# A change to a kernel

A Trainium2 kernel in Tile for eight cores. Each change is traced through the code before it is run; then its result is given, and at the end why.

## The reference

~~~python
import numpy as np
import jax
import jax.numpy as jnp
def _softmax(x, axis=-1):
    return jax.nn.softmax(x, axis=axis)
def _gelu(x):
    return jax.nn.gelu(x, approximate=True)
def _silu(x):
    return jax.nn.silu(x)
def _sigmoid(x):
    return jax.nn.sigmoid(x)
def _layernorm(x, axis=-1, eps=1e-05):
    m = jnp.mean(x, axis=axis, keepdims=True)
    v = jnp.var(x, axis=axis, keepdims=True)
    return (x - m) / jnp.sqrt(v + eps)
def _scatter_add(tgt, idx, src, axis=0):
    return tgt.at[idx].add(src)
def _segment_sum(src, seg, n):
    return jax.ops.segment_sum(src, seg, n)
kernel_name = 'mk_sandwich_d1_jaxref_r8_e9c993'
def setup_float32(seed: int=0):
    np.random.seed(seed)
    _w = jnp.asarray
    def _L0_attn_setup():
        import jax, jax.numpy as jnp
        import numpy as np
        B, T, C = (2, 256, 128)
        LAT = 32
        N_HEAD = 16
        HEAD_DIM = C // N_HEAD
        SCALE = 1.0 / np.sqrt(HEAD_DIM).astype(np.float32)
        key = jax.random.key(0)
        ks = jax.random.split(key, 9)
        s_in = 0.02
        return {'x': jax.random.normal(ks[0], (B, T, C), dtype=jnp.float32), 'wq_lat': jax.random.normal(ks[1], (C, LAT), dtype=jnp.float32) * s_in, 'wk_lat': jax.random.normal(ks[2], (C, LAT), dtype=jnp.float32) * s_in, 'wv_lat': jax.random.normal(ks[3], (C, LAT), dtype=jnp.float32) * s_in, 'wq_heads': jax.random.normal(ks[4], (LAT, C), dtype=jnp.float32) * s_in, 'wk_heads': jax.random.normal(ks[5], (LAT, C), dtype=jnp.float32) * s_in, 'wv_heads': jax.random.normal(ks[6], (LAT, C), dtype=jnp.float32) * s_in, 'w_proj': jax.random.normal(ks[7], (C, C), dtype=jnp.float32) * s_in, 'b_proj': jnp.zeros((C,), dtype=jnp.float32)}
    _L0_attn_in = _L0_attn_setup()
    def _L0_ffn_setup():
        import jax, jax.numpy as jnp
        import numpy as np
        D = 128
        E = 12
        HS = 2 * D
        HR = 3 * D
        TAU = 1.5
        def _geglu(h):
            a, g = jnp.split(h, 2, axis=-1)
            return a * jax.nn.gelu(g, approximate=False)
        key = jax.random.key(0)
        ks = jax.random.split(key, 12)
        def xavier(k, shape):
            fan_in, fan_out = (shape[-2], shape[-1])
            lim = jnp.sqrt(6.0 / (fan_in + fan_out))
            return jax.random.uniform(k, shape, jnp.float32, -lim, lim)
        x = jax.random.normal(ks[0], (2, 128, D), jnp.float32)
        Ws1 = xavier(ks[1], (D, 2 * HS))
        bs1 = jnp.zeros((2 * HS,), jnp.float32)
        Ws2 = xavier(ks[2], (HS, D))
        bs2 = jnp.zeros((D,), jnp.float32)
        We1 = xavier(ks[3], (E, D, 2 * HR))
        be1 = jnp.zeros((E, 2 * HR), jnp.float32)
        We2 = xavier(ks[4], (E, HR, D))
        be2 = jnp.zeros((E, D), jnp.float32)
        Wr = xavier(ks[5], (D, E))
        br = jnp.zeros((E,), jnp.float32)
        return {'x': x, 'Ws1': Ws1, 'bs1': bs1, 'Ws2': Ws2, 'bs2': bs2, 'We1': We1, 'be1': be1, 'We2': We2, 'be2': be2, 'Wr': Wr, 'br': br}
    _L0_ffn_in = _L0_ffn_setup()
    _d = {'L0_attn_x': _L0_attn_in['x'], 'L0_attn_wq_lat': _L0_attn_in['wq_lat'], 'L0_attn_wk_lat': _L0_attn_in['wk_lat'], 'L0_attn_wv_lat': _L0_attn_in['wv_lat'], 'L0_attn_wq_heads': _L0_attn_in['wq_heads'], 'L0_attn_wk_heads': _L0_attn_in['wk_heads'], 'L0_attn_wv_heads': _L0_attn_in['wv_heads'], 'L0_attn_w_proj': _L0_attn_in['w_proj'], 'L0_attn_b_proj': _L0_attn_in['b_proj'], 'L0_ffn_Ws1': _L0_ffn_in['Ws1'], 'L0_ffn_bs1': _L0_ffn_in['bs1'], 'L0_ffn_Ws2': _L0_ffn_in['Ws2'], 'L0_ffn_bs2': _L0_ffn_in['bs2'], 'L0_ffn_We1': _L0_ffn_in['We1'], 'L0_ffn_be1': _L0_ffn_in['be1'], 'L0_ffn_We2': _L0_ffn_in['We2'], 'L0_ffn_be2': _L0_ffn_in['be2'], 'L0_ffn_Wr': _L0_ffn_in['Wr'], 'L0_ffn_br': _L0_ffn_in['br']}
    _x0 = _d['L0_attn_x']
    _d['L0_attn_x'] = jax.random.normal(jax.random.fold_in(jax.random.key(0), 1), (16, 512, 128), dtype=_x0.dtype)
    del _x0
    return _d
def reference_float32(L0_attn_x, L0_attn_wq_lat, L0_attn_wk_lat, L0_attn_wv_lat, L0_attn_wq_heads, L0_attn_wk_heads, L0_attn_wv_heads, L0_attn_w_proj, L0_attn_b_proj, L0_ffn_Ws1, L0_ffn_bs1, L0_ffn_Ws2, L0_ffn_bs2, L0_ffn_We1, L0_ffn_be1, L0_ffn_We2, L0_ffn_be2, L0_ffn_Wr, L0_ffn_br):
    def _L0_attn_ref(x, wq_lat, wk_lat, wv_lat, wq_heads, wk_heads, wv_heads, w_proj, b_proj):
        import jax, jax.numpy as jnp
        import numpy as np
        B, T, C = (2, 256, 128)
        LAT = 32
        N_HEAD = 16
        HEAD_DIM = C // N_HEAD
        SCALE = 1.0 / np.sqrt(HEAD_DIM).astype(np.float32)
        Bx, Tx, Cx = x.shape
        q = x @ wq_lat @ wq_heads
        k = x @ wk_lat @ wk_heads
        v = x @ wv_lat @ wv_heads
        q = q.reshape(Bx, Tx, N_HEAD, HEAD_DIM).transpose(0, 2, 1, 3)
        k = k.reshape(Bx, Tx, N_HEAD, HEAD_DIM).transpose(0, 2, 1, 3)
        v = v.reshape(Bx, Tx, N_HEAD, HEAD_DIM).transpose(0, 2, 1, 3)
        att = jnp.einsum('bhqd,bhkd->bhqk', q, k) * SCALE
        causal = jnp.tril(jnp.ones((Tx, Tx), dtype=bool))
        att = jnp.where(causal[None, None], att, -jnp.inf)
        att = jax.nn.softmax(att, axis=-1)
        y = jnp.einsum('bhqk,bhkd->bhqd', att, v)
        y = y.transpose(0, 2, 1, 3).reshape(Bx, Tx, Cx)
        return y @ w_proj + b_proj
    def _L0_ffn_ref(x, Ws1, bs1, Ws2, bs2, We1, be1, We2, be2, Wr, br):
        import jax, jax.numpy as jnp
        import numpy as np
        D = 128
        E = 12
        HS = 2 * D
        HR = 3 * D
        TAU = 1.5
        def _geglu(h):
            a, g = jnp.split(h, 2, axis=-1)
            return a * jax.nn.gelu(g, approximate=False)
        B, T, Dm = x.shape
        xf = x.reshape(-1, Dm)
        ys = _geglu(xf @ Ws1 + bs1) @ Ws2 + bs2
        logits = (xf @ Wr + br) / TAU
        top_val, top_idx = jax.lax.top_k(logits, 2)
        top_w = jax.nn.softmax(top_val, axis=-1)
        onehot = jax.nn.one_hot(top_idx, E, dtype=x.dtype)
        w = jnp.einsum('nke,nk->ne', onehot, top_w)
        h = jnp.einsum('nd,edh->enh', xf, We1) + be1[:, None, :]
        act = _geglu(h)
        yE = jnp.einsum('enh,ehd->end', act, We2) + be2[:, None, :]
        yr = jnp.einsum('end,ne->nd', yE, w)
        return (ys + yr).reshape(B, T, Dm)
    x = L0_attn_x
    x = x + _layernorm(_L0_attn_ref(_layernorm(x, axis=-1), L0_attn_wq_lat, L0_attn_wk_lat, L0_attn_wv_lat, L0_attn_wq_heads, L0_attn_wk_heads, L0_attn_wv_heads, L0_attn_w_proj, L0_attn_b_proj), axis=-1)
    x = x + _layernorm(_L0_ffn_ref(_layernorm(x, axis=-1), L0_ffn_Ws1, L0_ffn_bs1, L0_ffn_Ws2, L0_ffn_bs2, L0_ffn_We1, L0_ffn_be1, L0_ffn_We2, L0_ffn_be2, L0_ffn_Wr, L0_ffn_br), axis=-1)
    return x
_drawn_inputs = setup_float32
def setup_float32(seed=0):
    import zlib
    import numpy as np
    out = dict(_drawn_inputs(seed))
    spreads = {'L0_attn_b_proj': (0.0, 0.1),
     'L0_ffn_bs1': (0.0, 0.1),
     'L0_ffn_bs2': (0.0, 0.1),
     'L0_ffn_be1': (0.0, 0.1),
     'L0_ffn_be2': (0.0, 0.1),
     'L0_ffn_br': (0.0, 0.1)}
    factors = {'L0_attn_wq_lat': 8.0,
     'L0_attn_wk_lat': 8.0,
     'L0_attn_wv_lat': 4.041,
     'L0_attn_wq_heads': 8.0,
     'L0_attn_wk_heads': 8.0,
     'L0_attn_wv_heads': 3.88,
     'L0_attn_w_proj': 3.796}
    for name, (base, spread) in spreads.items():
        noise = np.random.default_rng([zlib.crc32(name.encode()), seed]).standard_normal(out[name].shape)
        drawn = base * np.exp(spread * noise) if base else spread * noise
        out[name] = jnp.asarray(drawn.astype(out[name].dtype))
    for name, factor in factors.items():
        out[name] = (out[name] * factor).astype(out[name].dtype)
    return out
def setup_inputs():
    return {k: jnp.asarray(v).astype(jnp.bfloat16) for k, v in setup_float32(0).items()}
def reference(**inputs):
    out = reference_float32(**{k: v.astype(jnp.float32) for k, v in inputs.items()})
    return jax.tree.map(lambda v: v.astype(jnp.bfloat16), out)
~~~

## The kernel

This version passes the check below. Parts that the changes do not touch are left out, as marked.

~~~python
# ... lines 1 to 3 stand in the diff
BF = mybir.dt.bfloat16
F16 = mybir.dt.float16
F32 = mybir.dt.float32
U32 = mybir.dt.uint32
I16 = mybir.dt.int16
ACTF = mybir.ActivationFunctionType
ALU = mybir.AluOpType
AX = mybir.AxisListType
LIM = 60.0
RD = 4
NS = 1024
WIN = [min(512, NS // (r + 1)) for r in range(12)]
CAP = [320, 216, 170, 160, 148, 128, 112, 96, 88, 80, 72, 64]
ES = 768 + 384
ET = mybir.EngineType
def input_shard_spec():
    return {"L0_attn_x": (("core_a", "core_b", "hbm"), None, None)}
def kernel(tc, ins, outs):
    nc = tc.nc
    out = outs[0]
    V, G, S, T = nc.vector, nc.gpsimd, nc.scalar, nc.tensor
    SC = 1.0 / (8.0 ** 0.5)
    EPS = 1e-5
    with tc.sbuf_pool(name="const", bufs=1) as cp, tc.sbuf_pool(name="work", bufs=2) as wp, \
            tc.sbuf_pool(name="pp", bufs=5) as ppool, \
            tc.psum_pool(name="ps_m", bufs=2) as ps_m:
        cm_s, cm_y = tc.psum_pool(name="ps_s", bufs=2), tc.psum_pool(name="ps_y", bufs=1)
        ps_s, ps_y = cm_s.__enter__(), cm_y.__enter__()
        S.preload_act_table_set("natural_log_exp_and_others")
        x = cp.tile([128, 8, 128], BF, name="x")
        lat = cp.tile([128, 96], BF, name="lat")
        hd, hdv = cp.tile([64, 128], BF, name="hd"), cp.tile([32, 128], BF, name="hdv")
# ... lines 36 to 51 left out
        wflat = wall[:].rearrange("p e h -> p (e h)")
        wbr = wp.tile([128, 8, 512], BF, name="Pw")[:].rearrange("p a b -> p (a b)")
        wraw, brow = wbr[:, 0:524], wbr[:, 524:1048]
        bra = wp.tile([128, 4, 2, NS], F16, name="Poh", bufs=1)[:].rearrange("p a b c -> p (a b c)").bitcast(BF)
        brs = [bra[:, 2304 * i:2304 * i + 2304] for i in range(3)] + [wp.tile([128, 8, 512], BF, name="Pw")[:].rearrange("p a b -> p (a b)")[:, 0:2304]]
# ... lines 57 to 63 left out
        ws2 = cp.tile([128, 2, 128], BF, name="ws2")
        nc.sync.dma_start(out=ws2[:], in_=ins["L0_ffn_Ws2"][:, :].rearrange("(k p) d -> p k d", p=128))
        b2 = cp.tile([128, 128], BF, name="b2")
        gT = [cp.tile([128, 512], BF, name=f"gT{b}") for b in range(2)]
# ... lines 68 to 70 left out
        identb = cp.tile([128, 128], BF, name="identb")
# ... lines 72 to 74 left out
        mq = cp.tile([128, 8], F32, name="mq")
        epsc = cp.tile([128, 1], F32, name="epsc")
        nhalf = cp.tile([128, 8], F32, name="nhalf")
        onesj = cp.tile([128, 4, 32], BF, name="onesj")
        wpe = cp.tile([128, 128], BF, name="wpe")
        u32 = lambda ap: ap.bitcast(U32)
        vp, xg = [], []
        for b in range(2):
            vp.append(cp.tile([128, 4, 4, 160], BF, name=f"vp{b}"))
            xg.append(cp.tile([128, NS + 512], F16, name=f"xg{b}"))
        man = tc.manual_schedule(engines={ET.PE, ET.Activation, ET.DVE})
        man.__enter__()
        V.memset(onesj[:], 0.0)
        V.memset(wpe[:], 0.0)
        G.memset(ones[:], 1.0)
        G.affine_select(out=identb[:], in_=ones[:], pattern=[[1, 128]], compare_op=ALU.is_equal, fill=0.0, base=0, channel_multiplier=-1)
# ... lines 91 to 95 left out
        V.tensor_copy(out=ident[:], in_=identb[:])
        V.tensor_reduce(out=mq[:], in_=identb[:].rearrange("p (i j d) -> p j i d", i=2, j=8), axis=AX.XY, op=ALU.add)
        def warm(n):
            pm = ps_m.tile([128, 2, 128], F32, name="pm", tag="m")
            for _ in range(n):
                T.matmul(pm[:], lhsT=wpe[:], rhs=wpe[:].unsqueeze(1).broadcast_to([128, 2, 128]), start=True, stop=True)
        iota12 = cp.tile([128, 12], F32, name="iota12")
        iota_s = cp.tile([128, NS], F16, name="iota_s")
        info0 = cp.tile([128, 4], F32, name="info0")
        eoff = cp.tile([128, 12], F32, name="eoff")
        def late_consts():
            G.memset(u32(b2[:]), 0)
            nc.sync.dma_start(out=b2[0:12, :], in_=ins["L0_ffn_be2"][:, :])
            nc.sync.dma_start(out=b2[12:13, :], in_=one(ins["L0_ffn_bs2"][:]))
            G.memset(u32(brow[96:128]), 0)
            G.memset(u32(vp[1][:].rearrange("p a b c -> p (a b c)")), 0)
            G.affine_select(out=tri[:], in_=ones[:], pattern=[[1, 128]], compare_op=ALU.is_gt, fill=0.0, base=0, channel_multiplier=-1)
            G.iota(iota12[:], pattern=[[1, 12]], base=0, channel_multiplier=0, allow_small_or_imprecise_dtypes=True)
            G.iota(iota_s[:], pattern=[[1, NS]], base=0, channel_multiplier=0, allow_small_or_imprecise_dtypes=True)
            G.iota(info0[:], pattern=[[128, 4]], base=0, channel_multiplier=1, allow_small_or_imprecise_dtypes=True)
# ... lines 116 to 121 stand in the diff
                G.memset(u32(gT[b][:]), 0)
                G.memset(u32(xg[b][:, NS:]), 0)
            for i, t_ in enumerate(brs):
                G.memset(u32(t_[96:128]), 0)
                nc.sync.dma_start(out=t_[0:127].rearrange("p (e h) -> p e h", e=3), in_=ins["L0_ffn_We1"][3 * i:3 * i + 3, 127:128, :].rearrange("e p h -> p e h").broadcast_to([127, 3, 768]))
            for k in range(3):
                nc.sync.dma_start(out=wall[:, :, 768 + 128 * k:896 + 128 * k], in_=ins["L0_ffn_We2"][:, 128 * k:128 * k + 128, :].rearrange("e p d -> p e d"))
        def brow_load():
            nc.sync.dma_start(out=brow[0:127, 0:512], in_=ins["L0_ffn_Ws1"][127:128, :].broadcast_to([127, 512]))
            nc.sync.dma_start(out=brow[0:127, 512:524], in_=ins["L0_ffn_Wr"][127:128, :].broadcast_to([127, 12]))
        ws1 = cp.tile([128, 524], F16, name="ws1")
        wall16 = wflat.bitcast(F16).rearrange("p (e h) -> p e h", e=12)
        def fold_weights():
            V.tensor_tensor(out=ws1[:], in0=wraw, in1=brow, op=ALU.subtract)
            yield
            for i in range(4):
                V.tensor_tensor(out=wall16[:, 3 * i:3 * i + 3, 0:768], in0=wall[:, 3 * i:3 * i + 3, 0:768], in1=brs[i].rearrange("p (e h) -> p e h", e=3), op=ALU.subtract)
                yield
        def drain(g):
            for _ in g:
                pass
        def ln_stats(src, n, tag, act=False):
            st = wp.tile([128, n, 6], F32, name="st", tag="st" + tag)
# ... lines 145 to 150 left out
            if act:
                S.activation(out=rs[:], in_=mv[:, :, 1], func=ACTF.Ln, bias=epsc[:])
                S.activation(out=rs[:], in_=rs[:], func=ACTF.Exp, scale=-0.5)
            else:
                V.tensor_scalar(out=rs[:], in0=mv[:, :, 1], scalar1=EPS, scalar2=None, op0=ALU.add)
                G.tensor_tensor(out=rs[:], in0=rs[:], in1=nhalf[:, 0:n], op=ALU.pow)
            return mv, rs
        def normalized(src, mv, rs, xn, t0, n):
            for t in range(n):
                V.tensor_scalar(out=xn[:, t0 + t, :], in0=src(t), scalar1=mv[:, t, 0:1], scalar2=rs[:, t:t + 1], op0=ALU.subtract, op1=ALU.mult)
        mine = cp.tile([128, 8, 128], BF, name="mine")
# ... lines 162 to 166 left out
            pt = ps_m.tile([96, 128], BF, name="pm", tag="m")
# ... lines 168 to 175 left out
        def qkv(b, h, st):
# ... lines 177 to 183 left out
            pT = ps_m.tile([128, 2, 128], F16, name="pm", tag="m")
# ... lines 185 to 194 left out
            pk = ps_m.tile([128, 512], F32, name="pm", tag="m")
            T.matmul(pk[:, 0:256], lhsT=wqkv[:, 128:256], rhs=xT[:], start=True, stop=True)
            pq = ps_m.tile([128, 512], F32, name="pm", tag="m") if first else pk
            q0 = 0 if first else 256
            T.matmul(pq[:, q0:q0 + 256], lhsT=wqkv[:, 0:128], rhs=xT[:], start=True, stop=True)
            qT = wp.tile([128, 512], F16, name="qT", tag="qT")
# ... lines 201 to 205 left out
            pv = ps_m.tile([128, 2, 128], F32, name="pm", tag="m")
# ... lines 207 to 215 left out
        NG, NA = len(GROUPS), 3
# ... lines 217 to 228 left out
        def softexp(b, st, u):
            segs = GROUPS[u // 2]
            P = ppool.tile([128, 2, 512], BF, name="P")
            S.activation(out=P[:], in_=st.pop(("s", u))[:], func=ACTF.Exp, scale=SC)
            kb = segs[0][1]
            v_ = None
            if kb in (1, 3) and len(segs) == 4:
                v_ = P[:].rearrange("p s (a q) -> p s a q", a=4)
                pat = [[0, 2], [0, 4], [1, 128]]
            elif segs[-1][1] == kb:
                v_ = P[:].rearrange("p s (a q) -> p s a q", a=2)[:, :, :, 0:128]
                pat = [[0, 2], [0, 2], [1, 128]]
            if v_ is not None:
                G.affine_select(out=v_, in_=v_, pattern=pat, compare_op=ALU.is_ge, fill=0.0, base=0, channel_multiplier=-1)
            st["p", u] = P
        def pv_mm(b, st, gi, den):
# ... lines 245 to 247 left out
            dst = st["YD", h]
            first = bool(gi in (0, NA) and not den)
            last = bool(gi in (NA - 1, NG - 1) and den)
            Ps = [st["p", 2 * gi], st["p", 2 * gi + 1]]
            for si, (j, kb, co, q0, n) in enumerate(GROUPS[gi]):
                for i in range(4):
                    lh = onesj[:, j, :] if den else vp[b][:, kb, i, 32 * j:32 * j + 32]
                    T.matmul(dst[32 * i:32 * i + 32, den, q0 - 256 * h:q0 - 256 * h + n], lhsT=lh, rhs=Ps[i % 2][:, i // 2, co:co + n],
                             start=(first and si == 0), stop=(last and si == len(GROUPS[gi]) - 1), tile_position=(0, 32 * i), skip_group_check=True)
        def normalize(b, st, h):
            yd = st["YD", h]
            lnd = wp.tile([128, 256], F32, name="lnd", tag="gel", bufs=3)
            rec = wp.tile([128, 256], F32, name="rec")
            S.activation(out=lnd[:], in_=yd[:, 1, :], func=ACTF.Ln)
            S.activation(out=rec[:], in_=lnd[:], func=ACTF.Exp, scale=-1.0)
            if "MT" not in st:
                G.tensor_tensor(out=lnd[:], in0=lnd[:], in1=lnd[:], op=ALU.mult)
                if b + h == 0:
                    G.tensor_scalar(out=okd[:], in0=lnd[:], scalar1=LIM * LIM, scalar2=None, op0=ALU.is_le)
                else:
                    okn = wp.tile([128, 256], BF, name="okn", tag="gel", bufs=3)
                    G.tensor_scalar(out=okn[:], in0=lnd[:], scalar1=LIM * LIM, scalar2=None, op0=ALU.is_le)
                    G.tensor_tensor(out=okd[:], in0=okd[:], in1=okn[:], op=ALU.mult)
# ... lines 271 to 276 stand in the diff
        nslots = cp.tile([1, 2, 13], F32, name="nslots")
        def check_counts(b, regs):
            n = nslots[:, b]
            G.tensor_copy(out=n[:, 0:12], in_=regs[0:1, 1, :])
            d = wp.tile([1, 12], F32, name="dcount")
            G.tensor_tensor(out=d[:], in0=n[:, 1:13], in1=n[:, 0:12], op=ALU.subtract)
            G.tensor_tensor(out=d[:], in0=d[:], in1=caps[:], op=ALU.subtract)
            G.tensor_scalar(out=okc[:, 256 + 12 * b:268 + 12 * b], in0=d[:], scalar1=0.0, scalar2=128.0, op0=ALU.is_le, op1=ALU.mult)
        def unsafe():
            pz = ps_m.tile([1, 256], F32, name="pm", tag="m")
            T.matmul(pz[:], lhsT=ones[:, 0:1], rhs=okd[:], start=True, stop=True)
            V.tensor_copy(out=okc[:, 0:256], in_=pz[:])
            z = wp.tile([1, 2], F32, name="z")
            V.tensor_reduce(out=z[:, 0:1], in_=okc[:], axis=AX.X, op=ALU.min)
            fl = wp.tile([1, 2], I16, name="fl")
            V.tensor_scalar(out=fl[:, 0:1], in0=z[:, 0:1], scalar1=127.5, scalar2=None, op0=ALU.is_lt)
            _, v_ = nc.values_load_multi_w_load_instructions(fl[0:1, 0:1], engines=[ET.PE, ET.Activation, ET.DVE, ET.Pool, ET.SP], min_val=0, max_val=1,
                                                             skip_runtime_bounds_check_because="a comparison")
            return v_[0]
        def row_max(b, st):
            st["MT"] = wp.tile([128, 512], BF, name="MT", tag="qT")
            for qb in range(4):
                M = wp.tile([128, 128], BF, name="M", tag="Rv", bufs=1)
                V.memset(M[:], 0.0)
                for u in range(8):
                    s_ps = ps_s.tile([128, 2, 512], F32, name="s_ps")
                    for s in range(2):
                        hs = slice(64 * s, 64 * s + 64)
                        T.matmul(s_ps[:, s, :], lhsT=st["qm"][hs, u, 128 * qb:128 * qb + 128], rhs=st["kT"][hs, :], start=True, stop=True, tile_position=(64 * s, 0))
                    sc = wp.tile([128, 8, 512], BF, name="Pw")[:, 0:4, :].rearrange("p a b -> p (a b)").bitcast(F32).rearrange("p (s k) -> p s k", s=2)
                    S.copy(out=sc, in_=s_ps[:])
                    G.affine_select(out=sc, in_=sc, pattern=[[0, 2], [-1, 512]], compare_op=ALU.is_ge, fill=-3e38, base=128 * qb, channel_multiplier=1)
                    V.tensor_reduce(out=M[:, 2 * u:2 * u + 2], in_=sc, axis=AX.X, op=ALU.max)
                pt = ps_m.tile([128, 128], BF, name="pm", tag="m")
                T.transpose(pt[:], M[:], identb[:])
                V.tensor_scalar(out=st["MT"][:, 128 * qb:128 * qb + 128], in0=pt[:], scalar1=-1.0, scalar2=None, op0=ALU.mult)
        wproj, bproj = cp.tile([128, 128], F16, name="wproj"), cp.tile([128, 128], F16, name="bproj")
        def center_proj():
            for raw, dst in ((wraw2, wproj), (braw, bproj)):
                m = wp.tile([128, 1], F32, name="cmean", bufs=2)
# ... lines 317 to 319 left out
        def post(b, st, h):
            yT = st["yT", h]
            pa = ps_m.tile([128, 2, 128], F32, name="pm", tag="m")
# ... lines 323 to 325 left out
            if h == 0:
                st["xn2"] = wp.tile([128, 4, 128], F16, name="xn2")
                st["xT2"] = wp.tile([128, 512], F16, name="xT2")
                st["mx"] = wp.tile([128, 4, 8], F32, name="mx")
# ... lines 330 to 340 left out
            xn2, xT2 = st["xn2"], st["xT2"]
# ... lines 342 to 344 left out
            pT = ps_m.tile([128, 2, 128], F16, name="pm", tag="m")
# ... lines 346 to 349 left out
            pl = ps_m.tile([128, 2, 12], F32, name="pm", tag="m")
            for t in range(2):
                c0 = 256 * h + 128 * t
# ... lines 353 to 355 left out
            mx, ix, sel2, sel = st["mx"], st["ix"], st["sel2"], st["sel"]
            for t in range(2):
                V.max(out=mx[:, 2 * h + t, :], in_=lg[:, t, :])
            for t in range(2):
                V.max_index(out=ix[:, 2 * h + t, :], in_max=mx[:, 2 * h + t, :], in_values=lg[:, t, :])
            ixf = wp.tile([128, 2, 2], F32, name="ixf")
            V.tensor_copy(out=ixf[:], in_=ix[:, hs, 0:2].rearrange("p t k -> p k t"))
            V.tensor_tensor(out=sel2[:, :, hs, :], in0=iota12[:].unsqueeze(1).unsqueeze(1).broadcast_to([128, 2, 2, 12]),
                            in1=ixf[:].unsqueeze(3).broadcast_to([128, 2, 2, 12]), op=ALU.is_equal)
            V.tensor_tensor(out=sel[:, hs, :], in0=sel2[:, 0, hs, :], in1=sel2[:, 1, hs, :], op=ALU.add)
        def route(b, st):
            mx, sel2, sel = st["mx"], st["sel2"], st["sel"]
            pc = ps_m.tile([128, 5, 12], F32, name="pm", tag="m")
            for t in range(4):
                T.matmul(pc[:, t + 1:5, :], lhsT=ones[:], rhs=sel[:, t, :].unsqueeze(1).broadcast_to([128, 4 - t, 12]), start=(t == 0), stop=False, skip_group_check=True)
            T.matmul(pc[:, 0:4, :], lhsT=tri[:], rhs=sel[:], start=False, stop=True, skip_group_check=True)
# ... lines 372 to 374 left out
            V.scalar_tensor_tensor(out=key[:], in0=cnt[:, 4, :], scalar=16.0, in1=iota12[:], op0=ALU.mult, op1=ALU.subtract)
# ... lines 376 to 378 left out
            V.tensor_tensor(out=cm[:, 1], in0=cm[:, 0], in1=cnt[:, 4, :].unsqueeze(1).broadcast_to(q12), op=ALU.mult)
            ro = wp.tile([128, 2, 12], F32, name="ro")
            V.tensor_reduce(out=ro[:], in_=cm[:], axis=AX.X, op=ALU.add)
            posE = wp.tile([128, 4, 12], F32, name="posE")
            V.tensor_tensor(out=posE[:], in0=cnt[:, 0:4, :], in1=ro[:, 1, :].unsqueeze(1).broadcast_to([128, 4, 12]), op=ALU.add)
            pp_ = wp.tile([128, 2, 4, 12], F32, name="pp_")
            V.tensor_tensor(out=pp_[:], in0=sel2[:], in1=posE[:].unsqueeze(1).broadcast_to([128, 2, 4, 12]), op=ALU.mult)
            pos = wp.tile([128, 2, 4], F32, name="pos")
            V.tensor_reduce(out=pos[:], in_=pp_[:], axis=AX.X, op=ALU.add)
            st["pos"] = pos
            yield
            R = wp.tile([128, 12, 12], F32, name="R")
            V.tensor_tensor(out=R[:], in0=iota12[:].unsqueeze(2).broadcast_to(q12), in1=ro[:, 0, :].unsqueeze(1).broadcast_to(q12), op=ALU.is_equal)
            Rv = wp.tile([128, 2, 12, 12], F32, name="Rv", bufs=1)
            for k in range(2):
                V.tensor_tensor(out=Rv[:, k], in0=R[:], in1=(ro[:, 1, :] if k else eoff[:]).unsqueeze(1).broadcast_to(q12), op=ALU.mult)
            regs = wp.tile([128, 2, 12], F32, name="regs")
            V.tensor_reduce(out=regs[:], in_=Rv[:], axis=AX.X, op=ALU.add)
            ri = wp.tile([128, 2, 16], I16, name="ri")
            V.tensor_copy(out=ri[:, :, 0:12], in_=regs[:])
            st["ri"] = ri
# ... lines 400 to 411 stand in the diff
            G.memset(gate[:, :, 12:13], 1.0)
            G.tensor_tensor(out=gate[:, :, 0:12], in0=gt2[:, 0], in1=gt2[:, 1], op=ALU.add)
            info = wp.tile([128, 4, 2, 2], F16, name="info")
            for k in range(2):
# ... lines 416 to 427 stand in the diff
                px = ps_m.tile([128, 512], F32, name="pm", tag="m")
# ... lines 429 to 436 stand in the diff
                for t in range(4):
                    for k in range(2):
                        T.matmul(pi[:, blk, :], lhsT=P[:, t, k, 128 * blk:128 * blk + 128], rhs=info[:, t, k, :], start=(t + k == 0), stop=(t == 3 and k == 1))
# ... lines 440 to 471 stand in the diff
            for r in range(RD, 12):
# ... lines 473 to 543 stand in the diff
                G.tensor_tensor(out=nm[:], in0=mv[:, :, 0], in1=rs[:], op=ALU.mult)
                G.tensor_scalar(out=nm[:], in0=nm[:], scalar1=-1.0, scalar2=0.0, op0=ALU.mult, op1=ALU.add)
                for t in range(4):
                    S.activation(out=fin[:, t, :], in_=po[:, t, :], func=ACTF.Identity, scale=rs[:, t:t + 1], bias=nm[:, t:t + 1])
                G.tensor_tensor(out=mine[:, 0:4, :], in0=fin[:], in1=x1[:, 0:4, :], op=ALU.add)
            else:
                for t in range(4):
                    V.tensor_scalar(out=fin[:, t, :], in0=po[:, t, :], scalar1=mv[:, t, 0:1], scalar2=rs[:, t:t + 1], op0=ALU.subtract, op1=ALU.mult)
                V.tensor_tensor(out=mine[:, 4:8, :], in0=fin[:], in1=x1[:, 4:8, :], op=ALU.add)
        st0, st1 = {}, {}
        gens = {"A0": qkv(0, 0, st0), "B0": qkv(0, 1, st0), "A1": qkv(1, 0, st1), "B1": qkv(1, 1, st1),
                "pA0": post(0, st0, 0), "pB0": post(0, st0, 1), "pA1": post(1, st1, 0), "pB1": post(1, st1, 1),
                "r0": route(0, st0), "wv": qkv_weights(2, 3), "r1": route(1, st1), "f": fold_weights(), "d0": dispatch(0, st0)}
        go = lambda *names: [next(gens[n], None) for n in names]
        go("A0")
        warm(11)
        drain(qkv_weights(0, 2))
        go("A0", "A0", "B0", "A0")
        s_mm(0, st0, 0)
        s_mm(0, st0, 1)
        def attn(b, st, s0, nxt=None):
# ... lines 565 to 569 left out
            for u in range(2 * NG):
                hs = hooks.get(s0 + u, ())
                go(*[f for f in hs if isinstance(f, str)])
                softexp(b, st, u)
                for f in hs:
                    if not isinstance(f, str):
                        f()
                ahead(u + 2)
                if u >= 2:
                    pv_mm(b, st, u // 2 - 1, u % 2)
        def last0():
            for den in range(2):
                pv_mm(0, st0, NG - 1, den)
# ... lines 583 to 618 stand in the diff
                with tc.psum_pool(name="ps_s", bufs=2) as ps_s, tc.psum_pool(name="ps_y", bufs=1) as ps_y:
                    row_max(b, st)
                    for u in range(2 * NG):
                        s_mm(b, st, u)
                        softexp(b, st, u)
                        if u % 2:
                            for den in range(2):
                                pv_mm(b, st, u // 2, den)
                    for h in range(2):
                        normalize(b, st, h)
# ... lines 629 to 638 stand in the diff
                cc.remote_dma_broadcast_einops(every[:, b], mine[:, 4 * b:4 * b + 4, :].rearrange("p a c -> p (a c)"), remote_sem=cc.sems[b], repeat="R p f -> S p R f")
            for b in range(2):
                cc.wait_inc(cc.sems[b], 16, acquire=[every[:, b]])
        for b in range(2):
            for h in range(2):
                (nc.sync if h == 0 else nc.scalar).dma_start(out=ofl[b, h], in_=every[:, b, :, 256 * h:256 * h + 256])
~~~

## The check

Each version is built for the chip and then run in the instruction-level simulator with its race detector on. The run must end, and the outputs must be finite and agree with the reference within bounds. A version can fail by a data race, a semaphore race, a deadlock, NaN or inf, wrong values, a read of memory that it has not written, or a refusal by the build. The simulator fills memory that was never written with NaN and refuses most reads of bytes that still belong to an earlier tile. Tile gives a tile its slot at its first write; tiles of one tag take their slots in the order in which the code first writes them, while other ready work may be reordered; a deadlock over slots is found when the kernel is built. The race detector takes semaphore waits and drains, with what follows from them, as order. Queue order serves between TensorE's matmuls and transposes, except in the row-tile case below; on another engine it does not order a compute instruction's write after an earlier compute instruction's read, whatever the distance. It also counts as data races, when nothing orders them, two engines on one PSUM bank and 32-partition quadrant, reads included; two matmuls from different row tiles of one tiling mode into one bank and quadrant; and two Pool instructions in which different Q7 cores both read or both write the same 16 partitions, the cores being counted from each operand's start partition. A wait on an engine's compute instruction covers its earlier compute instructions. Most reads of SBUF or PSUM bytes last written under another tensor's name are refused, padding included.

## Change 1, to the kernel above

~~~diff
--- before.py
+++ after.py
@@ -1,3 +1,4 @@
+import math
 import concourse.bass as bass
 import concourse.tile as tile
 from concourse import mybir
@@ -116,6 +117,8 @@
             G.iota(eoff[:], pattern=[[ES, 12]], base=0, channel_multiplier=0, allow_small_or_imprecise_dtypes=True)
             brow_load()
             G.memset(nslots[:], float(NS))
+            G.memset(ebase[:], math.exp(1 / 1.5))
+            G.memset(mone[:], -1.0)
             for r in range(12):
                 G.memset(caps[:, r:r + 1], float(CAP[r]))
             for b in range(2):
@@ -271,6 +274,7 @@
             yT = wp.tile([128, 256], F16, name="yT")
             V.tensor_tensor(out=yT[:], in0=yd[:, 0, :], in1=rec[:], op=ALU.mult)
             st["yT", h] = yT
+        ebase, mone = cp.tile([128, 4], F32, name="ebase"), cp.tile([128, 4], F32, name="mone")
         okd = cp.tile([128, 256], BF, name="okd")
         okc = cp.tile([1, 280], F32, name="okc")
         caps = cp.tile([1, 12], F32, name="caps")
@@ -400,12 +404,13 @@
             if "MT" not in st:
                 check_counts(b, regs)
             yield
-            dlt = wp.tile([128, 4], F32, name="dlt")
-            V.tensor_tensor(out=dlt[:], in0=mx[:, :, 1], in1=mx[:, :, 0], op=ALU.subtract)
             w2 = wp.tile([128, 2, 4], F32, name="w2")
-            S.activation(out=dlt[:], in_=dlt[:], func=ACTF.Tanh, scale=0.5 / 1.5)
-            G.tensor_scalar(out=w2[:, 0, :], in0=dlt[:], scalar1=-0.5, scalar2=0.5, op0=ALU.mult, op1=ALU.add)
-            G.tensor_scalar(out=w2[:, 1, :], in0=dlt[:], scalar1=0.5, scalar2=0.5, op0=ALU.mult, op1=ALU.add)
+            e_ = wp.tile([128, 4], F32, name="dlt")
+            G.tensor_tensor(out=e_[:], in0=mx[:, :, 1], in1=mx[:, :, 0], op=ALU.subtract)
+            G.tensor_tensor(out=e_[:], in0=ebase[:], in1=e_[:], op=ALU.pow)
+            G.tensor_scalar(out=w2[:, 1, :], in0=e_[:], scalar1=1.0, scalar2=None, op0=ALU.add)
+            G.tensor_tensor(out=w2[:, 0, :], in0=w2[:, 1, :], in1=mone[:], op=ALU.pow)
+            G.tensor_tensor(out=w2[:, 1, :], in0=w2[:, 0, :], in1=e_[:], op=ALU.mult)
             gt2 = wp.tile([128, 2, 4, 12], F32, name="gt2")
             G.tensor_tensor(out=gt2[:], in0=sel2[:], in1=w2[:].unsqueeze(3).broadcast_to([128, 2, 4, 12]), op=ALU.mult)
             gate = wp.tile([128, 4, 13], BF, name="gate")
@@ -416,12 +421,12 @@
                 G.tensor_copy(out=info[:, :, k, 0], in_=info0[:])
                 G.tensor_copy(out=info[:, :, k, 1], in_=w2[:, k, :])
             st["info"], st["gate"] = info, gate
-        def onehots(b, pos):
-            P = wp.tile([128, 4, 2, NS], F16, name="Poh", bufs=1)
+        def onehots(st, h):
+            if h == 0:
+                st["P"] = wp.tile([128, 4, 2, NS], F16, name="Poh", bufs=1)
             for t in range(4):
                 for k in range(2):
-                    V.tensor_scalar(out=P[:, t, k, :], in0=iota_s[:], scalar1=pos[:, k, t:t + 1], scalar2=None, op0=ALU.is_equal)
-            return P
+                    V.tensor_scalar(out=st["P"][:, t, k, 512 * h:512 * h + 512], in0=iota_s[:, 512 * h:512 * h + 512], scalar1=st["pos"][:, k, t:t + 1], scalar2=None, op0=ALU.is_equal)
         def dispatch(b, st):
             P, xn2 = st["P"], st["xn2"]
             for h in range(2):
@@ -429,8 +434,10 @@
                 for t in range(4):
                     for k in range(2):
                         T.matmul(px[:], lhsT=xn2[:, t, :], rhs=P[:, t, k, 512 * h:512 * h + 512], start=(t + k == 0), stop=(t == 3 and k == 1))
-                    yield
-                (V.tensor_copy if h == 0 else S.copy)(out=xg[b][:, 512 * h:512 * h + 512], in_=px[:])
+                    if t < 3:
+                        yield
+                (V.tensor_copy if b == 0 else S.copy)(out=xg[b][:, 512 * h:512 * h + 512], in_=px[:])
+                yield
             info = st["info"]
             pi = ps_m.tile([128, 8, 2], F32, name="pm", tag="m")
             for blk in range(8):
@@ -440,32 +447,12 @@
             sinfo = wp.tile([128, 8, 2], F32, name="sinfo")
             V.tensor_copy(out=sinfo[:], in_=pi[:])
             st["si"] = sinfo
-        def scatter(b, sinfo):
-            Pw = wp.tile([128, 8, 512], BF, name="Pw")
+        def scatter(st):
+            st["Pw"] = wp.tile([128, 8, 512], BF, name="Pw")
             for blk in range(8):
-                V.tensor_scalar(out=Pw[:, blk, :], in0=iota_s[:, 0:512], scalar1=sinfo[:, blk, 0:1], scalar2=sinfo[:, blk, 1:2], op0=ALU.is_equal, op1=ALU.mult)
-            return Pw
-        def geglu(dst, nch, W, wa, wg, rhs, via_act=False):
-            per = max(1, min(nch, 512 // W))
-            for c0 in range(0, nch, per):
-                n = min(per, nch - c0)
-                hg = ps_f.tile([128, 512], F32, name="h", tag="h", bufs=4)
-                ha = ps_f.tile([128, 512], F32, name="h", tag="h", bufs=4)
-                for w_, h_ in ((wg, hg), (wa, ha)):
-                    for c in range(n):
-                        T.matmul(h_[:, W * c:W * c + W], lhsT=w_(c0 + c), rhs=rhs, start=True, stop=True)
-                gel = wp.tile([128, 512], BF, name="gel", bufs=3)
-                S.activation(out=gel[:, 0:n * W], in_=hg[:, 0:n * W], func=ACTF.Gelu)
-                if via_act:
-                    hb = wp.tile([128, 512], BF, name="hb", tag="qT")
-                    S.copy(out=hb[:, 0:n * W], in_=ha[:, 0:n * W])
-                    ha = hb
-                V.tensor_tensor(out=dst[:, c0:c0 + n, 0:W], in0=ha[:, 0:n * W].rearrange("p (c w) -> p c w", c=n),
-                                in1=gel[:, 0:n * W].rearrange("p (c w) -> p c w", c=n), op=ALU.mult)
-        def shared(b, xT2):
-            acts = wp.tile([128, 2, 512], BF, name="acts")
-            geglu(acts, 2, 512, lambda c: ws1[:, 128 * c:128 * c + 128], lambda c: ws1[:, 256 + 128 * c:384 + 128 * c], xT2[:], via_act=(b == 0))
-            return acts
+                V.tensor_scalar(out=st["Pw"][:, blk, :], in0=iota_s[:, 0:512], scalar1=st["si"][:, blk, 0:1], scalar2=st["si"][:, blk, 1:2], op0=ALU.is_equal, op1=ALU.mult)
+                if blk % 2:
+                    yield
         def fetch(b, ri):
             ws = {}
             _, wd = nc.values_load_multi_w_load_instructions(ri[0:1, 0, RD:12], engines=[ET.SP], min_val=0, max_val=11 * ES, skip_runtime_bounds_check_because="argsort of 12 expert counts")
@@ -473,71 +460,96 @@
                 ws[r] = wp.tile([128, ES], BF, name=f"wsort{r}", bufs=1)
                 nc.sync.dma_start(out=ws[r][:], in_=wflat[:, bass.ds(wd[r - RD], ES)])
             return ws
-        def experts(b, st, wsort, acts, cap):
+        def registers(st, rd):
             ri = st["ri"]
-            yg = wp.tile([128, NS + 512], BF, name="yg")
             why = "argsort of 12 expert counts; starts are sums of counts"
-            _, wo = nc.values_load_multi_w_load_instructions(ri[0:1, 0, 0:RD], engines=[ET.PE], min_val=0, max_val=11 * ES, skip_runtime_bounds_check_because=why)
-            _, so = nc.values_load_multi_w_load_instructions(ri[0:1, 1, 0:12], engines=[ET.PE], min_val=0, max_val=NS, skip_runtime_bounds_check_because=why)
-            _, sv = nc.values_load_multi_w_load_instructions(ri[0:1, 1, 0:12], engines=[ET.Activation], min_val=0, max_val=NS, skip_runtime_bounds_check_because=why)
+            _, st["wo"] = nc.values_load_multi_w_load_instructions(ri[0:1, 0, 0:rd], engines=[ET.PE], min_val=0, max_val=11 * ES, skip_runtime_bounds_check_because=why)
+            _, st["so"] = nc.values_load_multi_w_load_instructions(ri[0:1, 1, 0:12], engines=[ET.PE], min_val=0, max_val=NS, skip_runtime_bounds_check_because=why)
+            _, st["sv"] = nc.values_load_multi_w_load_instructions(ri[0:1, 1, 0:12], engines=[ET.Activation], min_val=0, max_val=NS, skip_runtime_bounds_check_because=why)
+        def stream(b, st, ranks, cap, via_act):
             w16 = wflat.bitcast(F16)
-            ups = {}
-            def up(r):
-                act = wp.tile([128, 3, 512], BF, name="act", bufs=3)
-                if r < RD:
-                    w1 = lambda c: w16[:, bass.ds(wo[r] + 128 * c, 128)]
-                    w2_ = lambda c: wflat[:, bass.ds(wo[r] + 768 + 128 * c, 128)]
-                else:
-                    ws_ = wsort[r][:]
-                    w1 = lambda c: ws_.bitcast(F16)[:, 128 * c:128 * c + 128]
-                    w2_ = lambda c: ws_[:, 768 + 128 * c:896 + 128 * c]
-                geglu(act, 3, cap[r], w1, lambda c: w1(3 + c), xg[b][:, bass.ds(so[r], cap[r])], via_act=(b == 0))
-                ups[r] = act, w2_
-            def down(r):
-                act, w2_ = ups.pop(r)
+            todo, downs = [], []
+            def product():
+                dst, c0, n, W, ha, gel, r, last = todo.pop()
+                V.tensor_tensor(out=dst[:, c0:c0 + n, 0:W], in0=ha[:, 0:n * W].rearrange("p (c w) -> p c w", c=n),
+                                in1=gel[:, 0:n * W].rearrange("p (c w) -> p c w", c=n), op=ALU.mult)
+                return [(r, dst)] if last and r >= 0 else []
+            def down(r, act):
                 W = cap[r]
+                w2_ = (lambda c: wflat[:, bass.ds(st["wo"][r] + 768 + 128 * c, 128)]) if r < len(st["wo"]) else (lambda c: st["ws"][r][:, 768 + 128 * c:896 + 128 * c])
                 py = ps_f.tile([128, 512], F32, name="y", tag="y", bufs=2)
                 for c in range(3):
                     T.matmul(py[:, 0:W], lhsT=w2_(c), rhs=act[:, c, 0:W], start=(c == 0), stop=(c == 2))
-                S.copy(out=yg[:, bass.ds(sv[r], W)], in_=py[:, 0:W])
-            cpool = (lambda shape, dt: ps_f.tile(shape, dt, name="y", tag="y", bufs=2)) if b == 0 else (lambda shape, dt: ps_m.tile(shape, dt, name="pm", tag="m"))
-            gate = st["gate"]
+                S.copy(out=st["yg"][:, bass.ds(st["sv"][r], W)], in_=py[:, 0:W])
+                st["down"] = r
+            for r in ranks:
+                if r < 0:
+                    W, nch, rhs = 512, 2, st["xT2"][:]
+                    w1 = lambda c: ws1[:, 128 * c:128 * c + 128]
+                    st["acts"] = dst = wp.tile([128, 2, 512], BF, name="acts")
+                else:
+                    if r == 0:
+                        st["yg"] = wp.tile([128, NS + 512], BF, name="yg")
+                    W, nch, rhs = cap[r], 3, xg[b][:, bass.ds(st["so"][r], cap[r])]
+                    if r < len(st["wo"]):
+                        w1 = lambda c: w16[:, bass.ds(st["wo"][r] + 128 * c, 128)]
+                    else:
+                        w1 = lambda c: st["ws"][r][:].bitcast(F16)[:, 128 * c:128 * c + 128]
+                    dst = wp.tile([128, 3, 512], BF, name="act", bufs=3)
+                per = max(1, min(nch, 512 // W))
+                for c0 in range(0, nch, per):
+                    n = min(per, nch - c0)
+                    hg = ps_f.tile([128, 512], F32, name="h", tag="h", bufs=4)
+                    ha = ps_f.tile([128, 512], F32, name="h", tag="h", bufs=4)
+                    for o, h_ in ((nch, hg), (0, ha)):
+                        for c in range(n):
+                            T.matmul(h_[:, W * c:W * c + W], lhsT=w1(o + c0 + c), rhs=rhs, start=True, stop=True)
+                    gel = wp.tile([128, 512], BF, name="gel", bufs=3)
+                    S.activation(out=gel[:, 0:n * W], in_=hg[:, 0:n * W], func=ACTF.Gelu)
+                    if via_act:
+                        hb = wp.tile([128, 512], BF, name="hb", tag="qT")
+                        S.copy(out=hb[:, 0:n * W], in_=ha[:, 0:n * W])
+                        ha = hb
+                    for d in downs:
+                        down(*d)
+                    downs = product() if todo else []
+                    todo.append((dst, c0, n, W, ha, gel, r, c0 + n == nch))
+                    yield
+            for d in downs:
+                down(*d)
+            for d in product():
+                down(*d)
+        def combine(b, st, cut):
+            gate, Pw = st["gate"], st["Pw"]
+            pg = ps_m.tile([13, 512], BF, name="pm", tag="m")
+            for t in range(4):
+                T.transpose(pg[:, 128 * t:128 * t + 128], gate[:, t, :], identb[:])
+            V.tensor_copy(out=gT[b][0:13, :], in_=pg[:])
+            yield
+            po = st["po"] = ps_m.tile([128, 4, 128], F32, name="pm", tag="m")
+            for t in range(4):
+                ts = slice(128 * t, 128 * t + 128)
+                T.matmul(po[:, t, :], lhsT=gT[b][:, ts], rhs=b2[:], start=(t == 0), stop=False, skip_group_check=True)
+                for c in range(2):
+                    T.matmul(po[:, t, :], lhsT=st["acts"][:, c, ts], rhs=ws2[:, c, :], start=False, stop=False, skip_group_check=True)
+            yield
             ys = wp.tile([128, 8, 128], BF, name="ys")
-            Pw = scatter(b, st["si"])
-            def opened():
-                pg = cpool([13, 512], BF)
-                for t in range(4):
-                    T.transpose(pg[:, 128 * t:128 * t + 128], gate[:, t, :], identb[:])
-                V.tensor_copy(out=gT[b][0:13, :], in_=pg[:])
-                po = cpool([128, 4, 128], F32)
-                for t in range(4):
-                    ts = slice(128 * t, 128 * t + 128)
-                    T.matmul(po[:, t, :], lhsT=gT[b][:, ts], rhs=b2[:], start=(t == 0), stop=False, skip_group_check=True)
-                    for c in range(2):
-                        T.matmul(po[:, t, :], lhsT=acts[:, c, ts], rhs=ws2[:, c, :], start=False, stop=False, skip_group_check=True)
-                return po
-            def slots(po, b0, b1):
-                pt_ = cpool([128, 8, 128], BF)
+            for b0, b1 in ((0, cut), (cut, 8)):
+                if b0 == b1:
+                    continue
+                pt_ = ps_m.tile([128, 8, 128], BF, name="pm", tag="m")
                 for blk in range(b0, b1):
-                    T.transpose(pt_[:, blk, :], yg[:, 128 * blk:128 * blk + 128], identb[:])
+                    T.transpose(pt_[:, blk, :], st["yg"][:, 128 * blk:128 * blk + 128], identb[:])
                 S.copy(out=ys[:, b0:b1, :], in_=pt_[:, b0:b1, :])
+                yield
                 for t in range(4):
                     for blk in range(b0, b1):
                         T.matmul(po[:, t, :], lhsT=Pw[:, blk, 128 * t:128 * t + 128], rhs=ys[:, blk, :], start=False, stop=(t == 3 and blk == 7), skip_group_check=True)
-            po = opened() if b else None
-            up(0)
-            for r in range(12):
-                if r < 11:
-                    up(r + 1)
-                down(r)
-                if b and r == 8:
-                    slots(po, 0, 6)
-            if b:
-                slots(po, 6, 8)
-            else:
-                po = opened()
-                slots(po, 0, 8)
+                yield
+        def finish_(b, st):
+            po = st["po"]
             mv, rs = ln_stats(lambda t: po[:, t, :], 4, "d")
+            yield
             fin = wp.tile([128, 4, 128], F32, name="fin", bufs=1)
             if b == 0:
                 nm = wp.tile([128, 4], F32, name="nm")
@@ -583,36 +595,63 @@
             normalize(0, st0, 1)
             warm(2)
         def hot0():
-            st0["P"] = onehots(0, st0["pos"])
+            onehots(st0, 0)
+            onehots(st0, 1)
         w = lambda: warm(1)
         hooks = {0: ["wv", "B0", late_consts, lambda: warm(4)], 1: ["wv", "B0", lambda: warm(2)], 2: ["A0", "B0", w], 3: [w], 4: ["A1", w], 5: [center_proj, w], 6: ["B0"], 7: ["A1", w],
                  8: ["B1", lambda: normalize(0, st0, 0), lambda: warm(2)], 9: ["A1", w], 10: ["A1"], 11: [w], 12: ["A1", "B1"], 13: ["B1", w], 14: ["B1"], 15: [w], 16: ["B1", "f"], 17: ["f", w],
                  18: ["f", w], 19: ["f", w], 20: ["pA0"], 21: [last0], 22: ["pA0", w], 23: ["pB0"], 24: ["pA0", w], 25: ["pB0", w], 26: ["pA0"], 27: ["pA0", "pB0"],
-                 28: ["pB0", lambda: normalize(1, st1, 0), lambda: warm(2)], 29: ["pB0"], 30: ["r0", w], 31: ["pA1", w], 32: [w], 33: ["pA1", w], 34: [hot0, w], 35: [w], 36: [w], 37: ["pA1", w],
-                 38: ["d0"], 39: ["d0"]}
+                 28: ["pB0", lambda: normalize(1, st1, 0), lambda: warm(2)], 29: ["pB0"], 30: ["r0", w], 31: ["pA1", "r0", w], 32: [w, "r0"], 33: ["pA1", w], 34: [hot0, w], 35: [w], 36: [w], 37: ["pA1", w],
+                 38: ["d0", "d0"], 39: ["d0", "d0"]}
         attn(0, st0, 0, st1)
         attn(1, st1, 2 * NG)
         for den in range(2):
             pv_mm(1, st1, NG - 1, den)
         normalize(1, st1, 1)
-        man.__exit__(None, None, None)
-        tc.no_sync_barrier()
         cm_y.__exit__(None, None, None)
         cm_s.__exit__(None, None, None)
         ofl = out[:, :, :].rearrange("(r b) (h p t) c -> b h p r (t c)", b=2, h=2, t=2)
         with tc.psum_pool(name="ps_f", bufs=1, reuse_waits="tile") as ps_f:
-            for n in ("r0", "d0", "f", "pA1", "pB1"):
-                drain(gens[n])
+            st0["ws"] = fetch(0, st0["ri"])
+            gens["e0"] = stream(0, st0, [-1] + list(range(12)), CAP, True)
+            gens["e1"] = stream(1, st1, [-1] + list(range(12)), CAP, False)
+            drain(gens["f"])
+            go("e0", "d0", "d0")
+            go("pB1")
+            go("d0", "d0")
+            registers(st0, RD)
+            go("pA1", "e0", "pA1")
+            go("d0", "pB1")
+            gens["s0"] = scatter(st0)
+            go("s0", "e0", "e0", "e0")
+            go("pB1")
+            go("s0", "e0", "e0")
+            go("pB1", "e0", "pB1", "e0")
+            go("r1", "e0", "s0", "e0")
+            onehots(st1, 0)
             go("r1")
-            st1["P"] = onehots(1, st1["pos"])
-            drain(gens["r1"])
-            drain(dispatch(1, st1))
-            for b, st in ((0, st0), (1, st1)):
-                acts = shared(b, st["xT2"])
-                ws = fetch(b, st["ri"])
-                experts(b, st, ws, acts, CAP)
-                if b == 0:
-                    bad = unsafe()
+            st1["ws"] = fetch(1, st1["ri"])
+            gens["d1"] = None
+            gens["d1"] = dispatch(1, st1)
+            go("e0", "d1", "d1", "e0", "d1", "d1")
+            onehots(st1, 1)
+            go("r1", "e0", "d1", "d1", "e0", "d1", "d1")
+            registers(st1, RD)
+            drain(gens["e0"])
+            go("s0", "e1", "e1", "d1")
+            gens["s1"], gens["c0"], gens["f0"] = scatter(st1), combine(0, st0, 8), finish_(0, st0)
+            go("e1", "c0", "e1", "c0", "e1", "c0", "e1", "c0", "s1", "e1", "f0", "s1", "e1", "s1", "f0", "e1", "s1")
+            gens["c1"], gens["f1"] = combine(1, st1, 6), finish_(1, st1)
+            go("c1", "e1", "c1")
+            while st1.get("down", -1) < 8:
+                go("e1")
+            go("c1", "e1", "c1")
+            drain(gens["e1"])
+            drain(gens["c1"])
+            drain(gens["f1"])
+            bad = unsafe()
+        man.__exit__(None, None, None)
+        tc.no_sync_barrier()
         with tc.If(bad > 0, preferred_fallthrough_block=False):
             for b in range(2):
                 st = {"qm": (st0, st1)[b]["qm"], "kT": (st0, st1)[b]["kT"]}
@@ -629,10 +668,14 @@
                         drain(post(b, st, h))
                 with tc.psum_pool(name="ps_f", bufs=1) as ps_f:
                     drain(route(b, st))
-                    st["P"] = onehots(b, st["pos"])
+                    onehots(st, 0)
+                    onehots(st, 1)
                     drain(dispatch(b, st))
-                    acts = shared(b, st["xT2"])
-                    experts(b, st, fetch(b, st["ri"]), acts, WIN)
+                    registers(st, 12)
+                    drain(scatter(st))
+                    drain(stream(b, st, [-1] + list(range(12)), WIN, False))
+                    drain(combine(b, st, 8))
+                    drain(finish_(b, st))
         every = cp.tile([128, 2, 8, 512], BF, name="every")
         with tc.collective(replica_groups=[list(range(8))], shared_outs=[every[:]], sems=2) as cc:
             for b in range(2):
~~~

### Trace

1. The diff, hunk by hunk.
 - `import math`, used by `ebase`.
 - `late_consts` gains memsets of `ebase` and `mone`, both `[128,4]` F32 in `cp`; their tiles are made beside `okd`.
 - The tail of `route` replaces ACT Tanh by Pool subtract, pow, add, pow and mult on `e_` (tile name "dlt") and `w2`.
 - `onehots(st, h)` fills `Poh` in halves of 512 columns. `dispatch` yields after its copy.
 - `scatter` becomes a generator over `st["Pw"]`. `geglu` and `shared` go.
 - `experts` becomes `registers`, `stream`, `combine` and `finish_`; these touch tags h (4), y (2), m (2), act and gel (3), qT, `yg` and `acts`.
 - Hooks: r0 now runs at 30, 31 and 32; d0 runs twice at 38 and twice at 39.
 - The manual schedule now covers the `ps_f` block. A new interleaving calls `fetch(0, ...)` first, then `drain(gens["f"])`.
 - The fallback under `tc.If` uses the new generators.

2. New gate arithmetic. With d = m2 - m1, `ebase ** d` is exp(d/1.5). Then w0 = (1+e)^-1 and w1 = w0*e. The old form 0.5 - 0.5*tanh(d/3) equals 1/(1+exp(d/1.5)), so the two agree. All operands are SBUF on Pool, starting at partition 0. `ebase` and `mone` are written by `late_consts` at hook 0, long before r0. The algebra closes this.

3. r0 and d0 counts. `route` yields after `st["pos"]` and after `check_counts`, so three nexts end it at hook 32 with `info` and `gate` set. `hot0` at 34 writes both halves of `P`. `dispatch` has four yields per half: hooks 38 and 39 finish half 0 and its copy into `xg[0]`; the two pairs of "d0" after the attention finish half 1, and the ninth next makes `pi` and `si`. `gens["s0"]` is created after that. Rank 0 of e0 first reads `xg[0]` on its third next, in `go("s0", "e0", "e0", "e0")`, so its bytes are written.

4. Half-written `P` of batch 1: `onehots(st1, 0)`, then four "d1" read columns 0:512; `onehots(st1, 1)`, then four more read 512:1024. `Poh` has one buffer; the last reader of batch 0's tile is the `pi` matmul of the ninth d0, issued earlier. Neither half is read unwritten.

5. Could the slots lock? Each `stream` step writes two h tiles; `product()` of step i-1 follows the matmuls of step i, so at most four are needed, and h has four. `down` comes one step after its product, with two y buffers. For m, `combine(0)` takes `pg`, `po`, `pt_`: with `po` held, `pg` is released by its copy before `pt_`. `finish_(0)` ends at the second "f0", before c1 takes its `pg` and `po`. px of half 1 can be open beside pB1's `pa`, which fits two slots; whether `post` holds more across its yields is in left-out lines.

6. Could `fetch(1)` overwrite `wsort4` to `wsort11` (bufs=1) while e0 still reads them? The new tile gets its slot at its first write, after all accessors of the old one; SP is outside the manual engines and no later e0 step needs SP. The DMA waits, PE goes on.

7. `combine(1)` with cut 6 reads 768 columns of `yg` after rank 8. Ranks descend by count, and the nine largest of twelve hold at least 9/12 of 1024 = 768 slots, so the columns are covered if the caps hold. The while loop ends because `down` reaches 8.

8. `fetch` reads `wflat[:, bass.ds(wd[r - RD], ES)]`. Who has written those bytes by then? `fold_weights` subtracts the last row and stores columns 0:768 of each expert as fp16 in the same bytes (`wall16`); before that they hold raw bf16. Its nexts: 1 does `ws1`, 2 does i=0 (experts 0-2), 3 does i=1 (3-5), 4 does i=2 (6-8), 5 does i=3 (9-11). The printed hooks contain "f" at 16, 17, 18 and 19 only: four nexts. So experts 9, 10 and 11 are still raw when the attention ends.

9. The removed loop `for n in ("r0", "d0", "f", "pA1", "pB1"): drain(gens[n])` ran the fifth fold before any `fetch`. Now the order is
 `st0["ws"] = fetch(0, st0["ri"])`
 ... `drain(gens["f"])`.
 The DMAs are traced as readers before the i=3 write, so the dependency between them is write-after-read: Tile holds the fold until the copies are done. No race arises and no schedule reverses the order; the copies of experts 9-11 are raw every time.

10. The effect. `stream` reads those tiles as `st["ws"][r][:].bitcast(F16)`. A raw bf16 weight near 0.07 has bits about 0x3D8F, which as fp16 is about 1.39; nothing subtracts the row 127 either. The results of these experts are finite but unrelated to the reference. Ranks 0 to 3 read `wflat` directly through `st["wo"]`; their matmuls come after the fold and are right. Only batch 0, ranks 4 to 11, is exposed: for a core to escape, all three experts must be among its four largest, and eight cores draw different counts. `fetch(1)` follows the fold and is right.

11. Could the fallback repair it? `unsafe()` tests only `okd` (denominators) and `okc` (counts against caps); neither sees a wrong weight. If it did fire, `registers(st, 12)` would read folded weights. The inputs appear fitted to CAP, so `bad` stays 0.

12. Other places. `Pw`: the third tile needs the slot of `wbr`, read by the first fold; the fourth needs `brs[3]`, read by the drained fold. Live address registers on PE rise to 32 while e0 and e1 overlap; the Trainium skill does not say how many there are, so a refusal there cannot be ruled out.

13. Weighing: the stale copy of experts 9-11 in `fetch(0)` is certain on every schedule, ordered and therefore silent to the race detector, and finite. Register pressure or a hidden slot hold is only possible. The forecast is a run that ends with wrong values for batch 0 tokens routed to those experts.

Verdict before the run: it gives wrong values (chance of passing: 4 in 100).

### Result

The version gave wrong values.

~~~text
AssertionError: relative error 2.306356e-01 > 2e-2
assert 0.2306355520995203 < 0.02
~~~

## Trying a fix

Steps 8 to 10 found this fault. The relative error 2.306356e-01 against the bound 2e-2 fits their raw experts 9, 10 and 11: `fetch(0, st0["ri"])` copies them from `wflat` before `drain(gens["f"])` makes the fifth fold. The repair drains the fold first.

~~~diff
--- before.py
+++ after.py
@@ -613,8 +613,8 @@
         ofl = out[:, :, :].rearrange("(r b) (h p t) c -> b h p r (t c)", b=2, h=2, t=2)
         with tc.psum_pool(name="ps_f", bufs=1, reuse_waits="tile") as ps_f:
+            drain(gens["f"])
             st0["ws"] = fetch(0, st0["ri"])
             gens["e0"] = stream(0, st0, [-1] + list(range(12)), CAP, True)
             gens["e1"] = stream(1, st1, [-1] + list(range(12)), CAP, False)
-            drain(gens["f"])
             go("e0", "d0", "d0")
             go("pB1")
~~~

With the fold traced first, the copies of batch 0 depend on it as read after write, so ranks 4 to 11 get folded fp16 weights, as batch 1 already does. The order of instructions on the Vector queue is unchanged, and no tile or slot is added, so the schedule that already built and ran stays free of a new deadlock. The remaining risk is a second wrong value, in the gates or the caps, hidden by the first. Chance of passing: 88 in 100.

The patched version passed the check.

The run confirms that draining the fold before `fetch` clears the wrong values; the patched version was not run on a chip. The patch cures the fault and adds no order beyond what the copies need: batch 0's copies now wait for the last fold, where before the fold waited for them. The rest of the change stands. The second wrong value that the forecast feared did not show within the bound, and the printed lines show no other place to mend.

## Why change 1 failed

The deciding rule comes from the code and from how Tile orders accesses: a copy takes what its source holds at its place in program order. The misplaced read was ordered as write-after-read, so no race could show it.

Before the change, the loop that drained `"f"` stood ahead of any `fetch` and protected these copies. A chip would copy the same unfolded bytes (not run).

The trace in hindsight. One side step proves false: step 12 has e0 and e1 overlap with 32 live PE values. `drain(gens["e0"])` stands before the first "e1", and when `registers(st1, RD)` is reached e0 has had 15 nexts, up to rank 9, so of batch 0 only `so[10]` and `so[11]` are still to be used on PE, which makes 18 with batch 1's 16. The forecast before the first run did not rest on it. Steps 8, 9 and 10 decided the case and hold. The failing result supports step 11's guess that `bad` stays 0 only in part: a fired fallback would have recomputed from folded weights, so `bad` stayed 0 on at least one core. Outside the fallback, the patched version loads the same 32 PE values for its streams (4 + 12 per batch, two batches) and keeps the PSUM tags of step 5, so neither stopped the build. Step 5 left `post`'s slots to left-out lines.

To carry over. When a reordering splits up a block that drained generators, count the nexts each generator has had and check that an in-place conversion stands, in program order, before the first read that needs the converted bytes. Tile keeps a misplaced read ordered, so no race report will show it.
